# A change to a kernel

A Trainium2 kernel in Tile for eight cores. Each change is traced through the code before it is run; then its result is given, and at the end why.

## The inputs

From the reference program:

~~~python
kernel_name = 'mk_vit_tower_d1_tok_img512_r4_0fbce1'
~~~

The reference program's inputs, by name, type and shape, before any split over the cores:

~~~text
x: bfloat16 [16, 128, 60, 108]
L0_tok_W: bfloat16 [128, 6272]
L0_tok_b: bfloat16 [128]
L0_attn_qkv_w: bfloat16 [384, 128]
L0_attn_qkv_b: bfloat16 [384]
L0_attn_out_w: bfloat16 [128, 128]
L0_attn_out_b: bfloat16 [128]
L0_ffn_ln1_g: bfloat16 [128]
L0_ffn_ln1_b: bfloat16 [128]
L0_ffn_Wq: bfloat16 [128, 128]
L0_ffn_bq: bfloat16 [128]
L0_ffn_Wk: bfloat16 [128, 128]
L0_ffn_bk: bfloat16 [128]
L0_ffn_Wv: bfloat16 [128, 128]
L0_ffn_bv: bfloat16 [128]
L0_ffn_Wo: bfloat16 [128, 128]
L0_ffn_bo: bfloat16 [128]
L0_ffn_gate_W: bfloat16 [128, 8]
L0_ffn_gate_b: bfloat16 [8]
L0_ffn_W1: bfloat16 [8, 128, 512]
L0_ffn_b1: bfloat16 [8, 512]
L0_ffn_W2: bfloat16 [8, 512, 128]
L0_ffn_b2: bfloat16 [8, 128]
~~~

## The kernel

This version passes the check below. Lines that stand in the diff are not repeated here, as marked.

~~~python
import numpy as np
import concourse.bass as bass
import concourse.tile as tile
from concourse import mybir
from concourse.masks import make_identity
F32 = mybir.dt.float32
BF16 = mybir.dt.bfloat16
F16 = mybir.dt.float16
ALU = mybir.AluOpType
ACTF = mybir.ActivationFunctionType
AX = mybir.AxisListType
T = 720
H = 8
# ... lines 14 to 20 stand in the diff
    inv = (1.0 / 10000.0 ** (np.arange(0, 16, 2, dtype=np.float32) / np.float32(16))).astype(np.float32)
    pos = np.zeros(T, np.float32)
    for c in range(4):
        pos[c * 128:(c + 1) * 128] = (c // 2) * 256 + np.arange(128) * 2 + c % 2
# ... lines 25 to 37 stand in the diff
        nc.vector.tensor_copy(self.idh[:], self.idf[:])
        self.neghalf = cp.tile([128, NCH], F32, name="neghalf")
        nc.vector.memset(self.neghalf[:], -0.5)
        self.ones0 = cp.tile([128, 128], BF16, name="ones0")
        nc.vector.memset(self.ones0[:], 0.0)
        nc.vector.memset(self.ones0[0:1, :], 1.0)
        self.x_sb = [self.big.tile([128, 60, 108], BF16, name=f"x{b}", tag=f"x{b}") for b in range(2)]
        self.wraw = self.big.tile([128, 6272], BF16, name="wraw", tag="bigA0")
        W, x = ins["L0_tok_W"], ins["x"]
        for lo, hi in ((0, 2096), (2096, 4192), (4192, 6272)):
            nc.sync.dma_start(out=self.wraw[:, lo:hi], in_=W[:, lo:hi])
        for lo, hi in ((0, 32), (32, 60)):
            nc.sync.dma_start(out=self.x_sb[0][:, lo:hi, :], in_=x[0, :, lo:hi, :])
        rows = cp.tile([40, 128], BF16, name="rows")
        nc.vector.memset(rows[:], 0.0)
        q = nc.scalar
        self.rows = rows
        self.qkvw = qkvw = cp.tile([128, 4, 128], BF16, name="qkvw")
        q.dma_start(out=qkvw[:, 0:3, :], in_=ins["L0_attn_qkv_w"][:, :].rearrange("(a p) c -> p a c", p=128))
        q.dma_start(out=qkvw[:, 3, :], in_=ins["L0_attn_out_w"][:, :])
        q.dma_start(out=rows[32:33, :], in_=ins["L0_tok_b"][:].unsqueeze(0))
        q.dma_start(out=rows[33:35, :], in_=ins["L0_attn_qkv_b"][0:256].rearrange("(a p) -> a p", p=128))
        q.dma_start(out=rows[35:36, :], in_=ins["L0_ffn_bq"][:].unsqueeze(0))
        q.dma_start(out=rows[36:37, :], in_=ins["L0_ffn_ln1_g"][:].unsqueeze(0))
        q.dma_start(out=rows[37:38, :], in_=ins["L0_ffn_ln1_b"][:].unsqueeze(0))
        cosd, sind = _rope_tables()
        sel = np.zeros((128, 8, 128), np.float16)
        sel[np.arange(8), np.arange(8), :] = 1.0
        hmd = np.tile(np.kron(np.eye(4), np.ones((16, 1))), (2, 1))
        self.tab = cp.tile([128, 2 * T + 12], F32, name="tab")
        nc.sync.dma_start(out=self.tab[:], in_=nc.inline_tensor(np.concatenate([cosd, sind, hmd, np.tile(np.arange(8, 0, -1), (128, 1))], 1).astype(np.float32), name="rope_tab")[:, :])
        self.cos, self.sin, self.hm = self.tab[:, 0:T], self.tab[:, T:2 * T], self.tab[:, 2 * T:2 * T + 4]
        self.w8 = self.tab[:, 2 * T + 4:2 * T + 12]
        for lo, hi in ((0, 32), (32, 60)):
            nc.sync.dma_start(out=self.x_sb[1][:, lo:hi, :], in_=x[1, :, lo:hi, :])
        brow = cp.tile([128, 5, 128], BF16, name="brow")
        nc.vector.memset(brow[:], 0.0)
        q.dma_start(out=brow[0:1, 0, :], in_=ins["L0_attn_qkv_b"][256:384].unsqueeze(0))
        q.dma_start(out=brow[0:1, 1, :], in_=ins["L0_attn_out_b"][:].unsqueeze(0))
        q.dma_start(out=brow[0:1, 2, :], in_=ins["L0_ffn_bv"][:].unsqueeze(0))
        q.dma_start(out=brow[0:1, 3, :], in_=ins["L0_ffn_bo"][:].unsqueeze(0))
        q.dma_start(out=brow[0:1, 4, 0:8], in_=ins["L0_ffn_gate_b"][:].unsqueeze(0))
        self.brow = brow
        w2 = cp.tile([128, 4, 128], BF16, name="w2nd")
        for i, n in enumerate(("Wq", "Wk", "Wv", "Wo")):
            nc.sync.dma_start(out=w2[:, i, :], in_=ins["L0_ffn_" + n][:, :])
        self.w2 = w2
        self.gateW = cp.tile([128, 8], BF16, name="gateW")
        nc.sync.dma_start(out=self.gateW[:], in_=ins["L0_ffn_gate_W"][:, :])
        self.b2p = cp.tile([128, 128], BF16, name="b2p")
        nc.vector.memset(self.b2p[:], 0.0)
        nc.sync.dma_start(out=self.b2p[0:8, :], in_=ins["L0_ffn_b2"][:, :])
        self.W1 = cp.tile([128, 8, 512], BF16, name="W1")
        self.W2 = cp.tile([128, 4, 8, 128], BF16, name="W2")
        self.sel = cp.tile([128, 8, 128], F16, name="sel")
        nc.sync.dma_start(out=self.sel[:], in_=nc.inline_tensor(sel, name="expert_sel")[:, :, :])
        self.b1p = cp.tile([128, 512], BF16, name="b1p")
        nc.gpsimd.memset(self.b1p[:], 0.0)
        nc.sync.dma_start(out=self.b1p[0:8, :], in_=ins["L0_ffn_b1"][:, :])
        nc.sync.dma_start(out=self.W1[:], in_=ins["L0_ffn_W1"][:, :, :].rearrange("e p f -> p e f"))
        for j in range(4):
            nc.sync.dma_start(out=self.W2[:, j], in_=ins["L0_ffn_W2"][:, j * 128:(j + 1) * 128, :].rearrange("e p d -> p e d"))
        self.wT = self.big.tile([128, 49, 128], BF16, name="wTok")
        self.vA = [[cp.tile([128, NCH, H, 17], F16, name=f"vA{b}{l}") for l in range(2)] for b in range(2)]
        self.mpad = [cp.tile([128, NCH, 128], F16, name=f"mpad{b}") for b in range(2)]
        self.mv = [[cp.tile([128, NCH, 2], F32, name=f"mv{b}{l}") for l in range(3)] for b in range(2)]
        self.mine = cp.tile([128, 2, NCH, 128], BF16, name="mine")
        for b in range(2):
            nc.gpsimd.memset(self.mine[:, b, 5, :], 0.0)
            for l in range(2):
                nc.gpsimd.memset(self.vA[b][l][:], 1.0)
            nc.gpsimd.memset(self.mpad[b][:], 0.0)
            for l in range(3):
                nc.gpsimd.memset(self.mv[b][l][:], 1.0)
    def setup2(self):
        nc, ins, cp, rows, qkvw = self.nc, self.ins, self.const, self.rows, self.qkvw
        ps = self.ms([128, 40], BF16)
# ... lines 115 to 126 stand in the diff
            s = src.rearrange("p (g r f) -> p g r f", r=2, f=4)
            nc.vector.tensor_scalar(d[:, :, 0, :], s[:, :, 1, :], -1.0, None, ALU.mult)
            nc.vector.tensor_copy(d[:, :, 1, :], s[:, :, 0, :])
        rot(wT[:, 4, :], wT[:, 0, :])
        rot(wT[:, 5, :], wT[:, 1, :])
        rot(rI[:, :], self.idb[:, :])
        self.wT1 = wT
        qb = cp.tile([128, 2], BF16, name="qb16")
        nc.vector.tensor_scalar(qb[:, 0:1], self.cols[:, 33:34], 0.25, None, ALU.mult)
        nc.vector.tensor_copy(qb[:, 1:2], self.cols[:, 34:35])
        ps = self.ms([128, 2], F32)
        nc.tensor.matmul(ps[:, :], lhsT=rI[:, :], rhs=qb[:, :], start=True, stop=True)
# ... lines 139 to 179 stand in the diff
        else:
            self.nc.vector.tensor_copy(out, in_)
    def tok_w(self, g):
        nc = self.nc
        v = self.wraw[:].rearrange("p (c k) -> p k c", k=49)
        ps = self.ms([128, 7, 128], BF16)
        for i in range(7):
# ... lines 187 to 192 stand in the diff
        self.h0T[b] = h0T
# ... lines 194 to 199 stand in the diff
                ps = self.psc.tile([128, 10, 36], F32, name="cv", tag="cv")
            for i, kk in enumerate(order):
                if b == 0 and hf == 0 and i % 7 == 0:
                    if i == 0:
                        self.tok_w(gs[0])
                    if i < 42:
                        self.tok_w(gs[i // 7 + 1])
                    else:
                        self.setup2()
                kh, kw = divmod(kk, 7)
                lo = max(10 * hf, 1 if kh < 3 else 0)
                hi = min(10 * hf + 9, (62 - kh) // 3)
                wl = 1 if kw < 3 else 0
                wh = min(35, (110 - kw) // 3)
                nh, nw = hi - lo + 1, wh - wl + 1
                r0, c0 = 3 * lo + kh - 3, 3 * wl + kw - 3
                rhs = self.x_sb[b][:, r0:r0 + 3 * (nh - 1) + 1:3, c0:c0 + 3 * (nw - 1) + 1:3]
# ... lines 217 to 223 stand in the diff
                if two:
                    i = i.rearrange("p (t c) -> p t c", c=2)
                if b == 0:
                    nc.scalar.activation(dst, i, ACTF.Identity, bias=self.cols[:, 32:33])
                else:
                    nc.vector.tensor_scalar(dst, i, self.cols[:, 32:33], None, ALU.add)
# ... lines 230 to 247 stand in the diff
            nc.tensor.transpose(ps[0:CH[c], i, :], self.h0T[b][:, c * 128:c * 128 + CH[c]], self.idf[:])
        h0 = self.h0[b]
        if g < 2:
            self.copy(h0[:, 2 * g:2 * g + 2, :], ps[:])
        else:
            self.copy(h0[:, 4, :], ps[:, 0, :])
            self.copy(h0[0:80, 5, :], ps[0:80, 1, :])
        yield from self.front(b, 0, g, h0)
    def front(self, b, l, g, src):
        nc = self.nc
        mv = self.mv[b][l]
        cs = [2 * g, 2 * g + 1]
        q0, nq = GQ[g]
        sl = slice(q0, q0 + nq)
        st = self.work.tile([128, 2, 6], F32, name="bnst", tag="bnst")
        for i, c in enumerate(cs):
            nc.vector.bn_stats(st[0:CH[c], i, :], src[0:CH[c], c, :])
            nc.vector.bn_aggr(mv[0:CH[c], c, :], st[0:CH[c], i, :])
        ve = self.work.tile([128, 2], F32, name="ve", tag="ve")
        nc.vector.tensor_scalar(ve[:], mv[:, 2 * g:2 * g + 2, 1], 1e-5, None, ALU.add)
        rs = self.work.tile([128, 2], F32, name="rs", tag="rs")
        nc.gpsimd.tensor_tensor(out=rs[:], in0=ve[:], in1=self.neghalf[:, 0:2], op=ALU.pow)
        if l == 1:
            a = self.x2[b]
            aa = [a[:, c, :] for c in cs]
        else:
            a = self.work.tile([128, 2, 128], F16, name="a", tag="a", bufs=3)
            aa = [a[:, i, :] for i in range(2)]
# ... lines 276 to 282 stand in the diff
            nc.tensor.transpose(ps[:, i * 128:i * 128 + n], aa[i][0:n, :], self.idh[0:n, 0:n])
# ... lines 284 to 294 stand in the diff
            yield from self.qk2(b, g, aT, sl, nq)
        w, bi = (self.wT1[:, 2, :], 0) if l == 0 else (self.w2[:, 2, :], 2)
        vA = self.vA[b][l]
        ps = self.ms([128, 2, 128], F32)
        for i, c in enumerate(cs):
            n = CH[c]
            nc.tensor.matmul(ps[0:n, i, :], lhsT=aT[:, i * 128:i * 128 + n], rhs=w, start=(i == 0), stop=False, skip_group_check=True)
            nc.tensor.matmul(ps[0:n, i, :], lhsT=self.ones0[:, 0:n], rhs=self.brow[:, bi, :], start=False, stop=True, skip_group_check=True)
        pv = ps[:].rearrange("p c (h d) -> p c h d", h=H)
        if g < 2:
            self.copy(vA[:, 2 * g:2 * g + 2, :, 0:16], pv)
# ... lines 306 to 313 stand in the diff
            if self.boot:
                self.nc.scalar.activation(kM[:, j, sl], k[:, 0:nq], ACTF.Copy, scale=self.hm[:, j:j + 1])
            elif j < 3:
                self.nc.vector.tensor_scalar(kM[:, j, sl], k[:, 0:nq], self.hm[:, j:j + 1], None, ALU.mult)
            else:
                self.nc.gpsimd.tensor_scalar(kM[:, j, sl], k[:, 0:nq], self.hm[:, j:j + 1], 1.0, ALU.mult, ALU.mult)
    def qk1(self, b, g, aT, sl, nq):
        nc = self.nc
        for qk in (1, 0):
            p = self.ms([128, 2, 256], F32)
            nc.tensor.matmul(p[:, 0, 0:nq], lhsT=self.wT1[:, qk, :], rhs=aT[:, 0:nq], start=True, stop=True, skip_group_check=True)
            nc.tensor.matmul(p[:, 1, 0:nq], lhsT=self.wT1[:, 4 + qk, :], rhs=aT[:, 0:nq], start=False, stop=True, skip_group_check=True)
            u = self.work.tile([128, 256], F32, name="ru", tag="ru")
# ... lines 327 to 339 stand in the diff
        nc.tensor.matmul(p[:, 0, 0:nq], lhsT=self.w2[:, 1, :], rhs=aT[:, 0:nq], start=True, stop=True, skip_group_check=True)
# ... lines 341 to 360 stand in the diff
                            p = slice(64 * t, 64 * t + 64)
# ... lines 362 to 373 stand in the diff
            avl[0] = [self.psa.tile([128, 2, H, 17], F32, name=f"av{t}", tag=f"av{t}") for t in range(2)]
        av = avl[0]
        n = CH[kc]
        nqc = [128, nq - 128]
        for t in range(2):
            for r in range(2):
                h = 4 * t + 2 * hg + r
                for qc in range(2):
                    o = r * nq + qc * 128
                    for u in range(2):
                        p = slice(64 * u, min(n, 64 * u + 64))
                        nc.tensor.matmul(av[u][0:nqc[qc], qc, h, :], lhsT=E[p, t, o:o + nqc[qc]], rhs=vA[p, kc, h, :],
                                         start=(kc == 0 and h == 0 and qc == 0), stop=(kc == NCH - 1), skip_group_check=True, tile_position=(64 * u, 0))
        if kc < NCH - 1 or hg == 0:
            return
        R = self.work.tile([128, 2, H], F32, name="R", tag="R")
        ac = self.work.tile([128, 2, H, 17], F32, name="ac", tag="ac")
        at = self.work.tile([128, 2, 128], F16, name="at", tag="at", bufs=3)
        groups = [(128, slice(0, 2))] if nq == 256 else [(128, slice(0, 1)), (80, slice(1, 2))]
# ... lines 393 to 402 stand in the diff
        wo, bi, res, dst = (self.wT1[:, 3, :], 1, self.h0[b], self.h1[b]) if l == 0 else (self.w2[:, 3, :], 3, self.x2[b], self.y[b])
        pt = self.ms([128, 256], F16)
        for qc in range(2):
# ... lines 406 to 412 stand in the diff
            nc.tensor.matmul(po[0:n, qc, :], lhsT=aT[:, qc * 128:qc * 128 + n], rhs=wo, start=(qc == 0), stop=False, skip_group_check=True)
            nc.tensor.matmul(po[0:n, qc, :], lhsT=self.ones0[:, 0:n], rhs=self.brow[:, bi, :], start=False, stop=True, skip_group_check=True)
        for n, s in groups:
# ... lines 416 to 425 stand in the diff
        sl = slice(q0, q0 + nq)
# ... lines 427 to 436 stand in the diff
            nc.tensor.matmul(lg[0:n, i, :], lhsT=self.ones0[:, 0:n], rhs=self.brow[:, 4, 0:8], start=False, stop=True, skip_group_check=True)
        ls = work.tile([128, 2, 8], F32, name="ls", tag="ls")
        if g < 2:
            nc.vector.tensor_copy(ls[:], lg[:])
        else:
            nc.vector.memset(ls[:], 0.0)
            nc.vector.tensor_copy(ls[:, 0, :], lg[:, 0, :])
            nc.vector.tensor_copy(ls[0:80, 1, :], lg[0:80, 1, :])
        def bc(v):
            return v.unsqueeze(2).to_broadcast([128, 2, 8])
        mx = work.tile([128, 2], F32, name="mx", tag="mx")
        nc.vector.tensor_reduce(mx[:], ls[:], axis=AX.X, op=ALU.max)
        d = work.tile([128, 2, 8], F32, name="gd", tag="gd")
        nc.vector.tensor_tensor(out=d[:], in0=ls[:], in1=bc(mx[:]), op=ALU.subtract)
        ex = work.tile([128, 2, 8], F32, name="ex", tag="ex")
        nc.scalar.activation(ex[:], d[:], ACTF.Exp)
        eq = work.tile([128, 2, 8], F32, name="eq", tag="eq")
        nc.vector.tensor_scalar(eq[:], d[:], 0.0, None, ALU.is_ge)
        nc.vector.tensor_tensor(out=eq[:], in0=eq[:], in1=self.w8.unsqueeze(1).to_broadcast([128, 2, 8]), op=ALU.mult)
        me = work.tile([128, 2], F32, name="me", tag="me")
        nc.vector.tensor_reduce(me[:], eq[:], axis=AX.X, op=ALU.max)
        oh = work.tile([128, 2, 8], F32, name="oh", tag="oh")
        nc.vector.tensor_tensor(out=oh[:], in0=eq[:], in1=bc(me[:]), op=ALU.is_equal)
        mp = self.mpad[b][:, 2 * g:2 * g + 2, :]
        nc.vector.tensor_copy(mp[:, :, 0:8], oh[:])
        gs = work.tile([128, 2], F32, name="gs", tag="gs")
        nc.vector.tensor_reduce(gs[:], ex[:], axis=AX.X, op=ALU.add)
        gw = work.tile([128, 2], F32, name="gw", tag="gw")
# ... lines 465 to 526 stand in the diff
        nc.vector.scalar_tensor_tensor(out, th, 1.0, x, ALU.add, ALU.mult)
    def gather(self):
        nc, tc = self.nc, self.tc
        every = self.big.tile([128, 8, 2 * NCH * 128], BF16, name="every", tag="x0")
        with tc.collective(replica_groups=[list(range(8))], shared_outs=[every[:]], sems=1) as cc:
            (recv,) = cc.sems
            cc.remote_dma_broadcast_einops(every[:], self.mine[:].rearrange("p b c d -> p (b c d)"), remote_sem=recv, repeat="R p f -> S p R f")
            cc.wait_inc(recv, 16, acquire=[every[:]])
        out = self.outs[0]
        ev = every[:].rearrange("p r (b f) -> p (r b) f", b=2)
        for g in range(2):
            eng = nc.sync if g == 0 else nc.scalar
            eng.dma_start(out=out[:, g * 256:g * 256 + 256, :].rearrange("r (p c) d -> p r (c d)", c=2), in_=ev[:, :, g * 256:g * 256 + 256])
        nc.sync.dma_start(out=out[:, 512:640, :].rearrange("r p d -> p r d"), in_=ev[:, :, 512:640])
# ... lines 541 to 548 stand in the diff
            tc.tile_pool(name="big", bufs=1) as self.big,
            tc.tile_pool(name="one", bufs=1) as self.one,
            tc.tile_pool(name="work", bufs=2) as self.work,
            tc.tile_pool(name="epool", bufs=7) as self.epool,
            tc.tile_pool(name="pss", bufs=2, space=bass.MemoryType.PSUM) as self.pss,
            tc.tile_pool(name="psa", bufs=1, space=bass.MemoryType.PSUM) as self.psa,
            tc.tile_pool(name="psc", bufs=1, space=bass.MemoryType.PSUM) as self.psc,
            tc.tile_pool(name="psm", bufs=1, space=bass.MemoryType.PSUM) as self.psm,
        ):
            def both(shape, dt, nm):
                return [self.one.tile(shape, dt, name=f"{nm}{b}", tag=f"{nm}{b}") for b in range(2)]
            self.h0 = both([128, NCH, 128], F32, "h0")
            self.h1 = both([128, NCH, 128], F32, "h1")
            self.y = both([128, NCH, 128], F32, "y")
            self.x2 = both([128, NCH, 128], F16, "x2")
            self.tT = both([128, T], F16, "tT")
            qs = [both([128, T], F16, f"q{l}") for l in range(2)]
            k1 = both([128, 4, T], F16, "kM")
            self.q = [[qs[l][b] for l in range(2)] for b in range(2)]
            with tc.manual_schedule(engines={mybir.EngineType.PE}):
                self.setup()
# ... lines 570 to 592 stand in the diff
~~~

## The check

Each version is built for the chip and then run in the instruction-level simulator with its race detector on. The run must end, and the outputs must be finite and agree with the reference within bounds. A version can fail by a data race, a semaphore race, a deadlock, NaN or inf, wrong values, a read of memory that it has not written, or a refusal by the build. The simulator fills memory that was never written with NaN and refuses most reads of bytes that still belong to an earlier tile. Tile gives a tile its slot at its first write; tiles of one tag take their slots in the order in which the code first writes them, while other ready work may be reordered; a deadlock over slots is found when the kernel is built. The race detector takes semaphore waits and drains, with what follows from them, as order. Queue order serves between TensorE's matmuls and transposes, except in the row-tile case below; on another engine it does not order a compute instruction's write after an earlier compute instruction's read, whatever the distance. It also counts as data races, when nothing orders them, two engines on one PSUM bank and 32-partition quadrant, reads included; two matmuls from different row tiles of one tiling mode into one bank and quadrant; and two Pool instructions in which different Q7 cores both read or both write the same 16 partitions, the cores being counted from each operand's start partition. A wait on an engine's compute instruction covers its earlier compute instructions. Most reads of SBUF or PSUM bytes last written under another tensor's name are refused, padding included.

## Change 1, to the kernel above

~~~diff
--- before.py
+++ after.py
@@ -14,7 +14,9 @@
 NCH = 6
 CH = [128, 128, 128, 128, 128, 80]
 GQ = [(0, 256), (256, 256), (512, 208)]
-WAIT = None
+HOLD = "hold"
+INF = float("inf")
+SEM = 0.17
 def input_shard_spec():
     return {"x": (("core_a", "core_b", "hbm"), None, None, None)}
 def _rope_tables():
@@ -25,13 +27,127 @@
     pos[512:] = np.arange(512, 720)
     ang = pos[None, :] * inv[:, None]
     return np.tile(np.cos(ang), (16, 1)).astype(np.float32), np.tile(np.sin(ang), (16, 1)).astype(np.float32)
+class Engine:
+    def __init__(self, kern, real, name):
+        self._kern, self._real, self._name = kern, real, name
+    def __getattr__(self, fn):
+        real, kern, name = getattr(self._real, fn), self._kern, self._name
+        def call(*a, **k):
+            kern.account(name, fn, a, k)
+            return real(*a, **k)
+        return call
+class Engines:
+    def __init__(self, kern, nc):
+        self._nc = nc
+        for n in ("tensor", "vector", "scalar", "gpsimd"):
+            setattr(self, n, Engine(kern, getattr(nc, n), n))
+    def __getattr__(self, n):
+        return getattr(self._nc, n)
+class Chain:
+    def __init__(self, gen, want=None, light=False):
+        self.gen, self.ready, self.held, self.started, self.light = gen, 0.0, None, False, light
+        self.key, self.bank = want if want else (None, False)
 class Kern:
     def __init__(self, tc, ins, outs):
-        self.tc, self.nc, self.ins, self.outs = tc, tc.nc, ins, outs
+        self.tc, self.nc, self.ins, self.outs = tc, Engines(self, tc.nc), ins, outs
+        self.t = dict(tensor=0.0, vector=0.0, scalar=0.0, gpsimd=0.0)
+        self.now, self.on = 0.0, "tensor"
+        self.banks = dict(sc=[0.0, 0.0], ms=[0.0], cv=[0.0])
+        self.tags, self.held, self.avfree = ["sc"], None, 0.0
+    def account(self, eng, fn, a, k):
+        if "dma" in fn:
+            return
+        out = k.get("out", a[0] if a else None)
+        n = 1
+        for d in out.shape[1:]:
+            n *= d
+        if eng == "tensor":
+            c = (n / 2000 + 0.014) / 2 if k.get("tile_position") else n / 2000 + 0.008
+        elif eng == "scalar":
+            c = n * 0.000833 + 0.1
+        elif eng == "gpsimd":
+            c = n * 0.33 if k.get("op") == ALU.pow else n * 0.0026 + 0.1
+        else:
+            w = 6 if fn == "reciprocal" else 1
+            if fn == "bn_stats":
+                n = 128
+            if fn == "tensor_reduce":
+                n = 16
+            c = n * 0.00104 * w + 0.07
+        if eng == self.on:
+            start = max(self.t[eng], self.now if eng != "tensor" else 0)
+        else:
+            start = max(self.t[eng], self.now + SEM)
+        self.t[eng] = self.now = start + c
+        self.on = eng
+    def mark(self, key):
+        self.done[key] = self.now + SEM
+    def rel(self):
+        if self.held:
+            tag, i = self.held
+            self.banks[tag][i] = self.now + SEM
+            self.held = None
+    def bank_time(self):
+        return min(min(self.banks[t]) for t in self.tags)
+    def step(self, ch):
+        self.now, self.on, self.held = self.t["tensor"], "tensor", ch.held
+        ch.started = True
+        try:
+            want = next(ch.gen)
+        except StopIteration:
+            self.rel()
+            (self.hi if ch in self.hi else self.lo).remove(ch)
+            return
+        if want is HOLD:
+            ch.held, self.held = self.held, None
+            ch.ready, ch.key, ch.bank = 0.0, None, False
+            return
+        self.rel()
+        ch.held, ch.ready = None, self.now + SEM
+        ch.key, ch.bank = want
+    def pick(self):
+        now, nxt, live = self.t["tensor"] + 0.02, INF, 0
+        if self.pend:
+            first, ready, fn = self.pend[0]
+            r = max(ready, self.avfree if first else 0.0)
+            if r <= now:
+                return fn, 0
+            nxt = min(nxt, r)
+        for ch in self.hi + self.lo[:self.width]:
+            if not ch.started and not ch.light and live >= 3:
+                continue
+            live += ch.started and not ch.light
+            r = ch.ready
+            if ch.key is not None:
+                if ch.key not in self.done:
+                    continue
+                r = max(r, self.done[ch.key])
+            if ch.bank:
+                r = max(r, self.bank_time())
+            if r <= now:
+                return ch, 0
+            nxt = min(nxt, r)
+        return None, nxt
+    def fill(self, until):
+        while self.t["tensor"] < until:
+            ch, nxt = self.pick()
+            if isinstance(ch, Chain):
+                self.step(ch)
+            elif ch is not None:
+                self.pend.pop(0)
+                self.now, self.on = self.t["tensor"], "tensor"
+                ch()
+            else:
+                assert min(nxt, until) < INF
+                self.t["tensor"] = min(max(nxt, self.t["tensor"]), until)
+    def need(self, key):
+        while key not in self.done:
+            self.fill(self.t["tensor"] + 0.1)
+        self.fill(self.done[key])
     def setup(self):
         nc, ins, cp = self.nc, self.ins, self.const
         self.idf = cp.tile([128, 128], F32, name="idf")
-        make_identity(nc, self.idf[:])
+        make_identity(self.tc.nc, self.idf[:])
         self.idb = cp.tile([128, 128], BF16, name="idb")
         self.idh = cp.tile([128, 128], F16, name="idh")
         nc.vector.tensor_copy(self.idb[:], self.idf[:])
@@ -115,12 +231,14 @@
         nc.tensor.transpose(ps[:, :], rows[:, :], self.idb[0:40, 0:40])
         self.cols = cp.tile([128, 40], F32, name="cols")
         nc.vector.tensor_copy(self.cols[:], ps[:])
+        self.rel()
         ps = self.ms([128, 4, 128], BF16)
         for i in range(4):
             nc.tensor.transpose(ps[:, i, :], qkvw[:, i, :], self.idb[:])
         wT = cp.tile([128, 6, 128], BF16, name="wT1")
         nc.vector.tensor_scalar(wT[:, 0, :], ps[:, 0, :], 0.25, None, ALU.mult)
         nc.vector.tensor_copy(wT[:, 1:4, :], ps[:, 1:4, :])
+        self.rel()
         rI = cp.tile([128, 128], BF16, name="rI")
         def rot(dst, src):
             d = dst.rearrange("p (g r f) -> p g r f", r=2, f=4)
@@ -139,41 +257,14 @@
         self.qkb = cp.tile([128, 4], F32, name="qkb")
         nc.vector.tensor_copy(self.qkb[:, 0:2], qb[:, :])
         nc.vector.tensor_copy(self.qkb[:, 2:4], ps[:, :])
+        self.rel()
     def ms(self, shape, dt):
-        if self.boot:
-            return self.pss.tile(shape, dt, name="msb", tag="sc")
-        return self.psm.tile(shape, dt, name="ms", tag="ms")
-    def tick(self, budget):
-        live, steps = 0, 0
-        for ent in list(self.hi):
-            if ent[1] is None and live >= 3:
-                continue
-            if ent[1]:
-                ent[1] -= 1
-            elif steps < self.maxsteps:
-                try:
-                    ent[1] = next(ent[0])
-                    steps += ent[1] is not None
-                except StopIteration:
-                    self.hi.remove(ent)
-                    steps += 1
-                    continue
-            live += ent[1] is not None
-        self.credit = min(self.credit + budget, budget)
-        skip = 0
-        while self.credit > 0 and skip < min(len(self.lo), self.width):
-            try:
-                r = next(self.lo[skip])
-                if r is WAIT:
-                    skip += 1
-                else:
-                    self.credit -= r
-            except StopIteration:
-                self.lo.pop(skip)
-    def need(self, key, budget=0.8):
-        while key not in self.done:
-            assert self.hi or self.lo, key
-            self.tick(budget)
+        tag = min(self.tags, key=lambda t: min(self.banks[t]))
+        i = self.banks[tag].index(min(self.banks[tag]))
+        self.t["tensor"] = max(self.t["tensor"], self.banks[tag][i])
+        self.banks[tag][i] = INF
+        self.held = (tag, i)
+        return dict(sc=self.pss, ms=self.psm, cv=self.psc)[tag].tile(shape, dt, name="m" + tag, tag=tag)
     def copy(self, out, in_):
         if self.boot:
             self.nc.scalar.copy(out, in_)
@@ -187,6 +278,7 @@
             nc.tensor.transpose(ps[:, i, :], v[:, g * 7 + i, :], self.idb[:])
         eng = nc.scalar.copy if g % 2 == 0 else nc.vector.tensor_copy
         eng(self.wT[:, g * 7:(g + 1) * 7, :], ps[:])
+        self.rel()
     def conv(self, b):
         nc = self.nc
         h0T = self.one.tile([128, T], F32, name="h0T", tag=f"h0T{b}")
@@ -194,6 +286,10 @@
         gs = [3, 0, 1, 2, 4, 5, 6]
         order = [24] + [g * 7 + i for g in gs for i in range(7) if g * 7 + i != 24]
         for hf in range(2):
+            if b == 1:
+                yield None, False
+                yield ("cvfree", hf), False
+                self.banks["cv"][0] = INF
             if b == 0 and hf == 1:
                 ps = self.psa.tile([128, 10, 36], F32, name="cv0", tag="av0")
             else:
@@ -217,7 +313,7 @@
                 nc.tensor.matmul(ps[:, lo - 10 * hf:hi + 1 - 10 * hf, wl:wh + 1], lhsT=self.wT[:, kk, :], rhs=rhs,
                                  start=(i == 0), stop=(i == 48))
                 if i < 48:
-                    yield 0.153
+                    yield HOLD
             flat = ps[:].rearrange("p a b -> p (a b)")
             def evac(dst, lo, hi, two):
                 i = flat[:, lo:hi]
@@ -230,18 +326,22 @@
             g1 = h0T[:, 256:512].rearrange("p (c t) -> p t c", c=2)
             if hf == 0:
                 evac(h0T[:, 0:256].rearrange("p (c t) -> p t c", c=2), 0, 256, True)
-                self.done.add(("h0T", b, 0))
+                self.mark(("h0T", b, 0))
                 evac(g1[:, 0:52, :], 256, 360, True)
             else:
                 evac(g1[:, 52:128, :], 0, 152, True)
                 evac(h0T[:, 512:720], 152, 360, False)
-                self.done.update({("h0T", b, 1), ("h0T", b, 2)})
-            yield 0.153 if b == 0 else 2.0
+                self.mark(("h0T", b, 1))
+                self.mark(("h0T", b, 2))
+            if (b, hf) == (0, 1):
+                self.avfree = self.now + SEM
+            else:
+                self.mark(("cvfree", b + hf))
+        if b == 1:
+            self.banks["cv"][0] = self.now + SEM
+            self.tags = ["ms", "cv"]
     def front0(self, b, g):
         nc = self.nc
-        while ("h0T", b, g) not in self.done:
-            yield None
-        yield 1
         ps = self.ms([128, 2, 128], F32)
         for i in range(2):
             c = 2 * g + i
@@ -276,7 +376,7 @@
         for i, c in enumerate(cs):
             n = CH[c]
             nc.vector.tensor_scalar(aa[i][0:n, :], src[0:n, c, :], mv[0:n, c, 0:1], rs[0:n, i:i + 1], ALU.subtract, ALU.mult)
-        yield 3
+        yield None, True
         ps = self.ms([128, 256], F16)
         for i, c in enumerate(cs):
             n = CH[c]
@@ -284,11 +384,11 @@
         if l == 2:
             aT = self.tT[b]
             nc.vector.tensor_scalar(aT[:, sl], ps[:, 0:nq], self.cols[:, 36:37], self.cols[:, 37:38], ALU.mult, ALU.add)
-            self.done.add(("front", b, l, g))
+            self.mark(("front", b, l, g))
             return
         aT = self.work.tile([128, 256], F16, name="aT", tag="aT", bufs=3)
         self.copy(aT[:, 0:nq], ps[:, 0:nq])
-        yield 0
+        yield None, True
         if l == 0:
             yield from self.qk1(b, g, aT, sl, nq)
         else:
@@ -306,8 +406,7 @@
         else:
             self.copy(vA[:, 4, :, 0:16], pv[:, 0])
             self.copy(vA[0:80, 5, :, 0:16], pv[0:80, 1])
-        yield 1
-        self.done.add(("front", b, l, g))
+        self.mark(("front", b, l, g))
     def masks(self, b, l, k, sl, nq):
         kM = self.kM[b][l]
         for j in range(4):
@@ -327,13 +426,15 @@
             w = self.work.tile([128, 256], F32, name="rw", tag="rw")
             nc.vector.scalar_tensor_tensor(u[:, 0:nq], p[:, 0, 0:nq], self.qkb[:, qk:qk + 1], self.cos[:, sl], ALU.add, ALU.mult)
             nc.vector.scalar_tensor_tensor(w[:, 0:nq], p[:, 1, 0:nq], self.qkb[:, 2 + qk:3 + qk], self.sin[:, sl], ALU.add, ALU.mult)
+            self.rel()
             if qk == 0:
                 nc.gpsimd.tensor_tensor(out=self.q[b][0][:, sl], in0=u[:, 0:nq], in1=w[:, 0:nq], op=ALU.add)
             else:
                 k = self.work.tile([128, 256], F16, name="k", tag="k")
                 (nc.gpsimd if self.boot else nc.vector).tensor_tensor(out=k[:, 0:nq], in0=u[:, 0:nq], in1=w[:, 0:nq], op=ALU.add)
                 self.masks(b, 0, k, sl, nq)
-            yield 0
+            self.now, self.on = self.t["tensor"], "tensor"
+            yield None, True
     def qk2(self, b, g, aT, sl, nq):
         nc = self.nc
         p = self.ms([128, 2, 256], F32)
@@ -341,20 +442,27 @@
         nc.tensor.matmul(p[:, 1, 0:nq], lhsT=self.w2[:, 0, :], rhs=aT[:, 0:nq], start=False, stop=True, skip_group_check=True)
         k = self.work.tile([128, 256], F16, name="k", tag="k")
         nc.vector.tensor_copy(k[:, 0:nq], p[:, 0, 0:nq])
+        nc.vector.tensor_scalar(self.q[b][1][:, sl], p[:, 1, 0:nq], self.cols[:, 35:36], 0.25, ALU.add, ALU.mult)
+        self.rel()
         self.masks(b, 1, k, sl, nq)
-        nc.vector.tensor_scalar(self.q[b][1][:, sl], p[:, 1, 0:nq], self.cols[:, 35:36], 0.25, ALU.add, ALU.mult)
-        yield 0
+        self.now, self.on = self.t["tensor"], "tensor"
+        yield None, True
     def attn(self, b, l):
         nc = self.nc
         q, kM, vA = self.q[b][l], self.kM[b][l], self.vA[b][l]
         for g, (q0, nq) in enumerate(GQ):
             self.need(("front", b, l, g))
-            self.boot, self.maxsteps = False, 1
+            if self.boot:
+                self.boot, self.tags = False, ["ms"]
             av = [None]
             for kc in range(NCH):
                 self.need(("front", b, l, kc // 2))
                 n = CH[kc]
                 for hg in range(2):
+                    while len(self.pend) > 5:
+                        self.fill(max(self.t["tensor"], self.pend[0][1], self.avfree if self.pend[0][0] else 0.0) + 0.01)
+                    self.fill(min(self.banks["sc"]))
+                    slot = self.banks["sc"].index(min(self.banks["sc"]))
                     sc = self.pss.tile([128, 2, 512], F32, name="sc", tag="sc")
                     for r in range(2):
                         for t in range(2):
@@ -362,12 +470,11 @@
                             nc.tensor.matmul(sc[0:n, t, r * nq:r * nq + nq], lhsT=kM[p, 2 * hg + r, kc * 128:kc * 128 + n], rhs=q[p, q0:q0 + nq],
                                              start=(r == 0), stop=True, skip_group_check=True, tile_position=(64 * t, 0))
                     E = self.epool.tile([128, 2, 512], BF16, name="E", tag="E")
+                    self.now, self.on = self.t["tensor"], "tensor"
                     nc.scalar.activation(E[0:n, :, 0:2 * nq], sc[0:n, :, 0:2 * nq], ACTF.Exp)
-                    self.pend.append((kc + hg == 0, lambda E=E, kc=kc, hg=hg, g=g, nq=nq, av=av: self.av(b, l, g, nq, kc, hg, E, vA, av)))
-                    for _ in range(2):
-                        if len(self.pend) > (4 if self.pend[0][0] else 2):
-                            self.pend.pop(0)[1]()
-                    self.tick(self.budget)
+                    self.banks["sc"][slot] = self.now + SEM
+                    self.pend.append((kc + hg == 0, self.now + SEM,
+                                      lambda E=E, kc=kc, hg=hg, g=g, nq=nq, av=av: self.av(b, l, g, nq, kc, hg, E, vA, av)))
     def av(self, b, l, g, nq, kc, hg, E, vA, avl):
         nc = self.nc
         if avl[0] is None:
@@ -393,10 +500,13 @@
         for n, s in groups:
             nc.vector.tensor_copy(ac[0:n, s], av[0][0:n, s])
             nc.vector.tensor_tensor(out=ac[0:n, s], in0=av[1][0:n, s], in1=ac[0:n, s], op=ALU.add)
+        self.avfree = self.now + SEM
+        for n, s in groups:
             nc.vector.reciprocal(R[0:n, s, :], ac[0:n, s, :, 16])
             nc.vector.tensor_tensor(out=at[0:n, s, :].rearrange("p c (h d) -> p c h d", h=H), in0=ac[0:n, s, :, 0:16],
                                     in1=R[0:n, s, :].unsqueeze(3).to_broadcast([n, s.stop - s.start, H, 16]), op=ALU.mult)
-        self.hi.append([self.post(b, l, g, nq, at, groups), 1])
+        self.hi.append(Chain(self.post(b, l, g, nq, at, groups), (None, True)))
+        self.hi[-1].ready = self.now + SEM
     def post(self, b, l, g, nq, at, groups):
         nc = self.nc
         nqc = [128, nq - 128]
@@ -406,7 +516,7 @@
             nc.tensor.transpose(pt[:, qc * 128:qc * 128 + nqc[qc]], at[0:nqc[qc], qc, :], self.idh[0:nqc[qc], 0:nqc[qc]])
         aT = self.work.tile([128, 256], F16, name="atT", tag="atT", bufs=3)
         nc.vector.tensor_copy(aT[:, 0:nq], pt[:, 0:nq])
-        yield 0
+        yield None, True
         po = self.ms([128, 2, 128], F32)
         for qc in range(2):
             n = nqc[qc]
@@ -416,10 +526,6 @@
             d = slice(2 * g + s.start, 2 * g + s.stop)
             nc.vector.tensor_tensor(out=dst[0:n, d, :], in0=po[0:n, s, :], in1=res[0:n, d, :], op=ALU.add)
         yield from self.front(b, l + 1, g, dst)
-    def mo(self, shape, dt):
-        if self.tail:
-            return self.pss.tile(shape, dt, name="mot", tag="sc")
-        return self.psc.tile(shape, dt, name="mo", tag="cv")
     def moe(self, b, g):
         nc = self.nc
         q0, nq = GQ[g]
@@ -427,10 +533,7 @@
         cs = [2 * g, 2 * g + 1]
         tT, acc = self.tT[b], self.y[b]
         work = self.work
-        while ("front", b, 2, g) not in self.done:
-            yield WAIT
-        yield WAIT
-        lg = self.mo([128, 2, 8], F32)
+        lg = self.ms([128, 2, 8], F32)
         for i, c in enumerate(cs):
             n = CH[c]
             nc.tensor.matmul(lg[0:n, i, :], lhsT=tT[:, c * 128:c * 128 + n], rhs=self.gateW[:], start=(i == 0), stop=False, skip_group_check=True)
@@ -465,62 +568,59 @@
         nc.vector.reciprocal(gw[:], gs[:])
         m = work.tile([128, 2, 8], F32, name="m", tag="m", bufs=3)
         nc.vector.scalar_tensor_tensor(m[:], oh[:], 0.5, bc(gw[:]), ALU.mult, ALU.mult)
-        yield WAIT
-        yield WAIT
-        yield WAIT
-        pt = self.mo([128, 256], F16)
+        yield None, True
+        pt = self.ms([128, 256], F16)
         for i, c in enumerate(cs):
             n = CH[c]
             nc.tensor.transpose(pt[:, i * 128:i * 128 + n], mp[0:n, i, :], self.idh[0:n, 0:n])
         ohT = work.tile([128, 256], F16, name="ohT", tag="ohT", bufs=3)
         nc.vector.tensor_copy(ohT[:, 0:nq], pt[:, 0:nq])
-        yield WAIT
         tM = work.tile([128, 8, 256], F16, name="tM", tag="tM")
         for e in range(0, 8, 2):
-            yield WAIT
-            ps = self.mo([128, 2, 256], F32)
+            yield None, True
+            ps = self.ms([128, 2, 256], F32)
             for i in range(2):
                 nc.tensor.matmul(ps[:, i, 0:nq], lhsT=self.sel[:, e + i, :], rhs=ohT[:, 0:nq], start=(i == 0), stop=True, skip_group_check=True)
             nc.vector.tensor_tensor(out=tM[:, e:e + 2, 0:nq], in0=ps[:, :, 0:nq], in1=tT[:, sl].unsqueeze(1).to_broadcast([128, 2, nq]), op=ALU.mult)
-        yield WAIT
-        ps = self.mo([128, 2, 128], F32)
+        yield None, True
+        ps = self.ms([128, 2, 128], F32)
         for i, c in enumerate(cs):
             n = CH[c]
             nc.tensor.matmul(ps[0:n, i, :], lhsT=ohT[:, i * 128:i * 128 + n], rhs=self.b2p[:], start=(i == 0), stop=True, skip_group_check=True)
         for i, c in enumerate(cs):
             n = CH[c]
             nc.vector.scalar_tensor_tensor(acc[0:n, c, :], ps[0:n, i, :], gw[0:n, i:i + 1], self.h1[b][0:n, c, :], ALU.mult, ALU.add)
-        yield WAIT
+        yield None, True
         hid = work.tile([128, 4, 256], BF16, name="hid", tag="hid")
         for jp in range(2):
-            ps = self.mo([128, 2, 256], F32)
+            ps = self.ms([128, 2, 256], F32)
             for jj in range(2):
                 j = 2 * jp + jj
                 for e in range(9):
                     w, r = (self.W1[:, e, j * 128:(j + 1) * 128], tM[:, e, 0:nq]) if e < 8 else (self.b1p[:, j * 128:(j + 1) * 128], ohT[:, 0:nq])
                     nc.tensor.matmul(ps[:, jj, 0:nq], lhsT=w, rhs=r, start=(jj == 0 and e == 0), stop=(e == 8), skip_group_check=True)
-                    yield 0.13
+                    yield HOLD
             self.gelu(hid[:, 2 * jp:2 * jp + 2, 0:nq], ps[:, :, 0:nq], nq)
-            yield WAIT
-        yield WAIT
+            yield None, True
         for i, c in enumerate(cs):
             n = CH[c]
             for hf in range(2):
-                ps = self.mo([128, 4, 128], F32)
+                ps = self.ms([128, 4, 128], F32)
                 for j in range(4):
                     nc.tensor.matmul(ps[0:n].rearrange("p e d -> p (e d)"), lhsT=hid[:, j, i * 128:i * 128 + n],
                                      rhs=self.W2[:, j, 4 * hf:4 * hf + 4, :].rearrange("p e d -> p (e d)"), start=(j == 0), stop=(j == 3))
-                    yield 0.25
+                    yield HOLD
                 for e in range(4):
                     o = self.mine[0:n, b, c, :] if hf == 1 and e == 3 else acc[0:n, c, :]
                     nc.vector.scalar_tensor_tensor(o, ps[0:n, e, :], m[0:n, i, 4 * hf + e:4 * hf + e + 1], acc[0:n, c, :], ALU.mult, ALU.add)
-                yield WAIT
-        self.done.add(("moe", b, g))
+                yield None, True
+        self.mark(("moe", b, g))
     def gelu(self, out, ps, nq):
         nc = self.nc
         c = 0.044715
         x, sq, th = (self.work.tile([128, 2, 256], F32, name=n, tag=n)[:, :, 0:nq] for n in ("gx", "gq", "gt"))
         nc.vector.tensor_copy(x, ps)
+        self.rel()
         nc.gpsimd.tensor_tensor(out=sq, in0=x, in1=x, op=ALU.mult)
         nc.vector.scalar_tensor_tensor(sq, sq, 1.0 / c, x, ALU.add, ALU.mult)
         nc.scalar.activation(th, sq, ACTF.Tanh, scale=float(np.sqrt(2.0 / np.pi) * c))
@@ -541,8 +641,8 @@
         nc.scalar.dma_start(out=out[:, 640:720, :].rearrange("r p d -> p r d"), in_=ev[0:80, :, 640:768])
     def run(self):
         tc, nc = self.tc, self.nc
-        self.hi, self.lo, self.done, self.pend = [], [], set(), []
-        self.budget, self.boot, self.maxsteps, self.credit, self.tail, self.width = 0.45, True, 6, 0.0, False, 1
+        self.hi, self.lo, self.done, self.pend = [], [], {}, []
+        self.boot, self.width = True, 2
         self.h0T = [None, None]
         with (
             tc.tile_pool(name="const", bufs=1) as self.const,
@@ -570,23 +670,20 @@
                 k2 = self.big.tile([128, 2, 4, T], F16, name="kM2", tag="bigA0")
                 self.kM = [[k1[b], k2[:, b]] for b in range(2)]
                 for b in range(2):
-                    self.lo.append(self.conv(b))
+                    self.lo.append(Chain(self.conv(b)))
                     for g in range(3):
-                        self.hi.append([self.front0(b, g), None])
+                        self.hi.append(Chain(self.front0(b, g), (("h0T", b, g), True)))
                 self.attn(0, 0)
-                self.lo += [self.moe(0, g) for g in range(3)]
+                self.lo += [Chain(self.moe(0, g), (("front", 0, 2, g), True)) for g in range(3)]
                 self.attn(0, 1)
                 self.attn(1, 0)
-                self.lo += [self.moe(1, g) for g in range(3)]
+                self.lo += [Chain(self.moe(1, g), (("front", 1, 2, g), True)) for g in range(3)]
                 self.attn(1, 1)
                 while self.pend:
-                    self.pend.pop(0)[1]()
-                    self.tick(0.5)
-                for g in range(3):
-                    self.need(("front", 1, 2, g))
-                self.tail, self.width = True, 2
+                    self.fill(self.t["tensor"] + 0.1)
+                self.tags = ["sc", "ms", "cv"]
                 while self.lo:
-                    self.tick(1.0)
+                    self.fill(self.t["tensor"] + 0.1)
                 self.gather()
 def kernel(tc, ins, outs):
     Kern(tc, ins, outs).run()
~~~

### Trace

1. Hunks in order.
 - `WAIT` goes; `HOLD`, `INF`, `SEM` come.
 - `Engine`/`Engines` wrap four engines, and `account` keeps a modelled clock for each. `Chain`, `step`, `pick`, `fill`, `need` replace `tick`. `make_identity` takes the real nc.
 - `setup2`, `tok_w`: `self.rel()` after PSUM evacuation.
 - `ms` picks a tag among `sc`, `ms`, `cv` by modelled free time.
 - `conv`: yields `HOLD`, marks keys, sets `avfree`; conv(1) waits for `cvfree`.
 - `front0`, `front`, `qk1`, `qk2`, `post`: yields become (key, bank); `qk2` moves the q write before the masks.
 - `attn`/`av`: pending av closures carry a ready time; `avfree` guards tags `av0`, `av1`.
 - `moe`: `mo` becomes `ms`, with `HOLD` inside accumulations.
 - `run`: chains, `width` 2, a new tail.

2. Operands and names. `account` reads `k.get("out", a[0] ...)` and its `.shape`; the visible non-DMA calls pass an access pattern first or as `out=`. DMA calls return early on `"dma" in fn`. `nc.sync` and `nc.inline_tensor` reach the real object through `Engines.__getattr__`. No engine operand changes. Closed.

3. Can `ms` take a held bank (value INF)? In moe each `ms` follows a yield with bank True, or the initial `(("front", ..), True)`. `pick` then requires `bank_time() <= now`, so INF is not chosen. In `qk1`, `rel()` precedes the next yield. `tok_w` and `setup2` run under tag `sc`, and each releases before the next `ms`. A HOLD chain has key None, bank False and ready 0.0, so it can always resume. Closed by `if ch.bank: r = max(r, self.bank_time())`.

4. Tag `cv`. conv(0) half 0 uses it and marks `("cvfree", 0)`. conv(1) half 0 waits for that key; it marks `("cvfree", 1)` and half 1 waits for that. `ms` gets `cv` only by `self.tags = ["ms", "cv"]` at the end of conv(1). Closed.

5. Tag `av0`, one buffer. conv(0) half 1 writes `self.psa.tile([128, 10, 36], F32, name="cv0", tag="av0")` over 49 taps and yields HOLD between them. `av` allocates `av0` too. The guard is `r = max(ready, self.avfree if first else 0.0)`. But `avfree` starts as `self.avfree = 0.0`, and only the end of half 1 sets `self.avfree = self.now + SEM`. While half 1 is open the guard is 0.0. Question: can the first av be picked before the last tap of half 1? TensorE sits in `manual_schedule`, so its order is the code's. The clocks decide, and they are deterministic.

6. Model from T0, the end of half 0's last tap, in µs. Evacuations on scalar: .170 to .483 (256 elements), then to .670 (104). `h0T` 0 is marked at .653. The first tap of half 1 switches back to tensor, so it starts at .670 + .170 = .840 and ends at 1.028. A 36×10 tap costs .188, a 35×10 tap .183. With kh = 6, `(62 - kh) // 3` = 18 leaves 9 rows: .170 and .166.

7. front0(0,0), picked at 1.028.
 - Two transposes of .072 reach 1.172; scalar copy 1.342 to 1.655.
 - bn_stats/bn_aggr on two chunks start at 1.825; `ve` ends at 2.448.
 - `pow` (2 × .33) runs 2.618 to 3.278; two normalisations end at 3.854; ready 4.024.
 - Taps fill the gap. The next step starts at 4.125, transposes end at 4.269, scalar copy at 4.752, ready 4.922.
 - `qk1` for k starts at 5.016 and PE ends at 5.288; vector ends at 6.131, gpsimd at 7.067. Four boot masks on scalar run 7.237 to 8.490.
 - q's matmuls run 5.471 to 5.743. V waits for a bank at 6.301: matmuls 6.297 (pick adds .02) to 6.585. Its scalar copy queues behind the masks, 8.490 to 8.803. `("front",0,0,0)` is marked at 8.973.

8. Taps done by then. Order is 24, the rest of kh 3, then kh 0, 1, 2, 4, 5, 6. At 6.585 four taps of kh 2 are out. kh 2 ends at 7.144 and kh 4 at 8.440; three taps of kh 5 take PE to 8.989, where `need` returns. Left: four taps of kh 5 and seven of kh 6, about 1.92.

9. attn(0,0), g = 0. It needs only front 0 for kc 0 and 1.
 - kc 0, hg 0: four score matmuls at .071 reach 9.273; Exp of 1024 elements (.953) runs 9.443 to 10.396. The pending av, first = True, is ready at 10.566.
 - hg 1: Exp left `self.on` at scalar, so the scores start at 10.566 and reach 10.850; Exp ends at 11.973, bank free 12.143.
 - kc 1, hg 0: `fill` to 10.566. TensorE's clock is already past that, so no tap is issued. Eleven taps remain. Scores reach 12.427.
 - kc 1, hg 1: `fill` to 12.143 issues none either, and the scores reach 14.004. At kc 2 `need` waits for `("front", 0, 0, 1)`, and `pick` looks at `pend` before any chain: r = max(10.566, 0.0), which is below 14.024. It returns the av closure.

10. Consequence. PE order now holds 38 taps into `cv0`, then av matmuls whose first write of `av[0]` needs the sole `av0` slot, then the last eleven taps. The slot is freed only after `evac` has read `cv0`. Those reads depend on tap i = 48 (`stop=(i == 48)`), which is behind the av on the same PE order. `manual_schedule` fixes that order, so the taps cannot pass. The cycle is slot → evac → last tap → av matmul → slot.

11. Margin. Five taps are about .83 µs, and the eleven left about 1.92. For the guard to be harmless, the front would have to be about 1.92 slower in the model, and the lines costed in step 7 are printed. `tile_position=(64 * t, 0)` is a non-empty tuple, so the halved cost applies. Earlier gpsimd memsets total about 16 µs and end near 19, while half 0, with its waits for tok_w evacuations, ends past 20, so they do not delay `pow` at T0 + 2.6. The finding holds.

12. Remaining places. `qk2` now reads both halves of `p` on vector, then `rel()`; Tile tracks the bank itself. Taking x1 and x2 as one pair, moe with width 2 has two `m`/`tM`/`hid` sets: `hid` and `tM` have two buffers, `m` and `ohT` three. In the tail all tags open only after `pend` is empty. No earlier fault appears.

13. Weighing. The wrapping and bank bookkeeping close. The unset `avfree` during conv(0) half 1 lets the first av overtake eleven taps in the fixed PE order while needing the slot they still fill. It comes at the first av and does not depend on runtime timing, only on the modelled clocks. The forecast is a slot deadlock found when the kernel is built.

Verdict before the run: it deadlocks (chance of passing: 10 in 100).

### Result

The version deadlocked.

~~~text
concourse.bass_interp.DeadlockException: Deadlock detected!
Tile every_5561 (needed by I-5563, InstRemoteDMABroadcastHostgenTriggerAnt from kernel.py::631) is waiting for a slot of tag 'x0' of pool 'big' (bufs=1); all of that tag's slots are held by x0_153.
Tile av0_491 (needed by I-493, InstMatmult from kernel.py::37) is waiting for a slot of tag 'av0' (without tag= or offset=, a tile's tag is its name) of pool 'psa' (bufs=1); all of that tag's slots are held by cv0_376.
If the tiles on a line above must be live at the same time, raise bufs= for their tag or give some of them another tag.
Core 0, ins I-494, InstMatmult from kernel.py::37 deadlocked waiting for instruction I-493, InstMatmult from kernel.py::37 to start in instruction I-494
Core 0, ins I-495, InstMatmult from kernel.py::37 deadlocked waiting for instruction I-493, InstMatmult from kernel.py::37 to start in instruction I-495
~~~

## Trying a fix

Steps 5, 9 and 10 found it: `av0_491`, needed by I-493, waits for the single `av0` slot held by `cv0_376`, whose last taps follow in PE order. The `x0` line is the wait behind it. The repair must close the `avfree` guard until `evac` is issued, and keep `fill` from receiving an infinite limit.

~~~diff
--- before.py
+++ after.py
@@ -54,5 +54,5 @@
         self.now, self.on = 0.0, "tensor"
         self.banks = dict(sc=[0.0, 0.0], ms=[0.0], cv=[0.0])
-        self.tags, self.held, self.avfree = ["sc"], None, 0.0
+        self.tags, self.held, self.avfree = ["sc"], None, INF
     def account(self, eng, fn, a, k):
         if "dma" in fn:
@@ -461,5 +461,5 @@
                 for hg in range(2):
                     while len(self.pend) > 5:
-                        self.fill(max(self.t["tensor"], self.pend[0][1], self.avfree if self.pend[0][0] else 0.0) + 0.01)
+                        self.fill(self.t["tensor"] + 0.1)
                     self.fill(min(self.banks["sc"]))
                     slot = self.banks["sc"].index(min(self.banks["sc"]))
~~~

With `avfree` infinite, `pick` cannot return the first av closure before conv(0) half 1 has issued its evacuation. The held conv chain stays ready, so it advances, and finite limits satisfy the assertion in `fill`. At most five closures stand before a new E, six after it, within seven buffers. The new order shifts later modelled clocks; a slot or race fault hidden behind the first deadlock, likely among the work tags, is the remaining risk. Chance of passing: 82 in 100.

The patched version passed the check.

The run confirms that the build ends and the check passes with both hunks, but it was not run on a chip. It does not show the count of taps left at the pick, nor what the second hunk does alone. By the printed code the second hunk is not needed, so the demand above to keep an infinite limit from `fill` was too strong. More than five closures stand in `pend` only after kc 2, whose `need` waits for `("front", 0, 0, 1)` and so for `h0T` 1. The step of conv(0) that marks `h0T` 1 also sets `avfree`, so the old line would have read a finite time. The patch cures the fault: the first av waits for the evacuation of `cv0`, which it needs anyway. The loop over `pend` gives up its exact target time for steps of 0.1.

## Why change 1 failed

The rule that decides the case is that a tile holds its slot until all its accesses, writes and reads, have finished; here the tag has one buffer, and the last taps into `cv0` stand behind the av matmul on an engine whose order is fixed by the code. It comes from the code's `bufs=1` and `manual_schedule` and from the message.

Before the change no clock chose the first av. It was popped only when more than four closures stood in `pend`, and `self.tick(self.budget)` ran the chains after each set of four score matmuls. The fifth closure comes at kc 2, after `need` has waited for front 1, which starts only when half 1's evacuation has been issued and `h0T` 1 added to `done`. So the count kept the first av behind the evacuation, without naming it. The change lets an av go as soon as its modelled time is reached, with only two to four closures in `pend`, and so loses that order.

On a chip. The build stops while the instructions are being ordered, so no program exists and nothing reaches a chip.

The trace in hindsight. Steps 5 and 9 decided it: the guard of 0.0, then the pick of the av with eleven taps left.

Step 7, "matmuls 6.297 ... to 6.585", is false: `ms` lifts the tensor clock to the bank time 6.301, so they run to 6.589. The tensor times after that in steps 8 and 9 are .004 low: 8.993 for 8.989, with Exp ready at 10.570 and bank free at 12.147. No pick changes. Step 11, "about .83 µs", recounts to .841.

Step 11's "end near 19" and "past 20" hold on the printed costs: the modelled memsets end at about 18.5, and half 0 runs past 22. The deadlock agrees with step 11 that the margin was too small, though no run prints the clocks.

Two uses of "only" are too strong. In step 4, the tail's `self.tags = ["sc", "ms", "cv"]` also gives `cv` to `ms`, though after conv(1). In step 5, `av` sets `avfree` too, after a group's last evacuation, though not before half 1 ends. Neither changes the forecast.

To carry over. When a hand-written scheduler guards a slot with a free time, check that the time is set to busy no later than when the slot's first user takes it, including a borrower of the same tag that yields in mid-accumulation on a manually ordered engine.
